# A change to a kernel

A Trainium2 kernel in raw Bass. Each change is traced through the code before it is run; then its result is given, and at the end why.

## The inputs

From the reference program:

~~~python
kernel_name = 'mk_gnn_resnorm_d4_gnn_r32_a93b61'
~~~

The reference program's inputs, by name, type and shape:

~~~text
x: float32 [3125, 256]
src: int32 [50000]
dst: int32 [50000]
edge_attr_50: float32 [50000, 50]
edge_type_2: int32 [50000]
edge_weight: float32 [50000]
L1_gnn_query: float32 [64, 256]
L1_gnn_gate_w1: float32 [512, 256]
L1_gnn_gate_b1: float32 [256]
L1_gnn_gate_w2: float32 [256, 256]
L1_gnn_gate_b2: float32 [256]
L1_gnn_W1: float32 [2, 768, 512]
L1_gnn_q1: float32 [512, 4]
L1_gnn_k1: float32 [512, 4]
L1_gnn_b1: float32 [512]
L1_gnn_W2: float32 [2, 512, 512]
L1_gnn_q2: float32 [512, 4]
L1_gnn_k2: float32 [512, 4]
L1_gnn_b2: float32 [512]
L1_gnn_W3: float32 [2, 512, 128]
L1_gnn_q3: float32 [128, 1]
L1_gnn_k3: float32 [128, 1]
L1_gnn_b3: float32 [128]
L1_gnn_proj_w: float32 [128, 256]
L1_gnn_proj_b: float32 [256]
L2_gnn_aw_W: float32 [256, 256]
L2_gnn_aw_b: float32 [256]
L2_gnn_m1_W: float32 [50, 256]
L2_gnn_m1_b: float32 [256]
L2_gnn_m2_W: float32 [256, 256]
L2_gnn_m2_b: float32 [256]
L2_gnn_o1_W: float32 [256, 256]
L2_gnn_o1_b: float32 [256]
L2_gnn_o2_W: float32 [256, 256]
L2_gnn_o2_b: float32 [256]
L3_gnn_W: float32 [256, 256]
L3_gnn_b: float32 [256]
~~~

## The kernel

This version passes the check below. Parts that the changes do not touch are left out, as marked.

~~~python
from contextlib import ExitStack
import numpy as np
import concourse.bass as bass
from concourse import mybir
F32 = mybir.dt.float32
I32 = mybir.dt.int32
ALU = mybir.AluOpType
ACT = mybir.ActivationFunctionType
AX = mybir.AxisListType
N, E, D = 3125, 50000, 256
P = 125
NT, ET = N // P, E // P
EC = 100
NEC = ET // EC
# ... lines 15 to 18 left out
G = 4
NG = NCH // G
STAGES = NG + 2
NCOL = (STAGES + 2) * G
LV = 6
U = 16
HF = 4
Q4 = U // HF
STEPS = ET + NT - 1
KS = -(-STEPS // U) * U
NODE_SHIFT = 0.5 / P - 0.5
T = 12
NS = KS // T
H4 = 4 * T
MW = 4 * P + 1
TWO_PI_HI, TWO_PI_LO = 6.28125, 0.0019353071795864769
# ... lines 35 to 40 stand in the diff
    for lv in range(LV):
        b = t // (1 << lv)
        masks[:, lv] = ((b[:, None] + 1 == b[None, :]) & (b[None, :] % 2 == 1))[:, None, :]
    ident = np.eye(128, dtype=np.float32)
    masks[:, LV] = ident[:, None, :]
    iota = np.broadcast_to(np.arange(512, dtype=np.float32), (128, 512))
# ... lines 47 to 52 left out
    return dict(c_masks=masks, c_heads=heads, c_ident=ident, c_iota=np.ascontiguousarray(iota), c_column=column, c_tri=tri,
                c_low=np.ascontiguousarray(tri.T))
class Mem:
# ... lines 56 to 64 left out
    def sb(self, name, shape, dt=F32):
        return self.ctx.enter_context(self.nc.sbuf_tensor(f"{self.phase}_{name}_sb", shape, dt))
    def ps(self, name, shape=(128, 512)):
        return self.ctx.enter_context(self.nc.psum_tensor(f"{self.phase}_{name}_ps", list(shape), F32))
    def sem(self, name):
        self.sems.append(self.nc.alloc_semaphore(f"{self.phase}_{name}"))
        return self.sems[-1]
EP, EF = 125, 400
SUBS = 4
WIN = 8
NF = 4
BATCH, NBATCH = 25, 5
SPLIT = 13
def layer0_list(nc, mem, dr, col, turns):
# ... lines 79 to 85 left out
    carry, fresh, rank, place, chunk = (mem.sb(n, [EP, EF]) for n in ("carry", "fresh", "rank", "place", "chunk"))
    planes = mem.sb("planes", [EP, 6, EF])
    offset, total, first = mem.sb("offset", [EP, 1]), mem.sb("total", [EP, 1]), mem.sb("first", [EP, 1])
# ... lines 89 to 93 left out
    NTB = BATCH * SUBS
# ... lines 95 to 108 left out
    vec = nc.vector
    half_rows = (SPLIT, BATCH - SPLIT)
    def pick_tiles(b):
        at = b * NTB
# ... lines 113 to 320 left out
    masks = mem.sb("masks", [128, LV + 1, G, 128])
# ... lines 322 to 344 left out
    vec = nc.vector
# ... lines 346 to 357 left out
            def load(group, q):
                rows = dr["rho"].rearrange("c r -> (c r)")[bass.ds(group * (G * R), G * R)]
                sp.dma_start(rb[q][:].rearrange("p g r -> p (g r)"), rows.partition_broadcast(128)).then_inc(
                    (sems["rb_in0"], sems["rb_in1"])[q], 16)
# ... lines 362 to 571 left out
    shape = [EC, NEC, P]
# ... lines 573 to 576 left out
    k["etile"] = mem.sb("k_etile", [1, KS + U], I32)
# ... lines 578 to 581 left out
    k["place"], k["value"] = mem.sb("k_place", [P, ET], I32), mem.sb("k_value", [P, ET, 2], I32)
    k["bucket"] = mem.sb("k_bucket", [1, KS], I32)
    k["q_row"] = mem.sb("k_q_row", [P, NT], I32)
    k["first"] = mem.sb("k_first", [EC, NEC], I32)
# ... lines 586 to 589 left out
    shape = [EC, NEC, P]
# ... lines 591 to 598 left out
    f = {n: mem.sb("f_" + n, shape) for n in ints}
# ... lines 600 to 617 left out
    landed, floats, counted, placed = (mem.sem("o_" + n) for n in ("landed", "floats", "counted", "placed"))
    stored, back, turned, copied = (mem.sem("o_" + n) for n in ("stored", "back", "turned", "copied"))
    member, summed, taken, cosine = (mem.sem("o_" + n) for n in ("member", "summed", "taken", "cosine"))
    local, ends_made, dl_turned, dl_copied, masked, mask_out = (mem.sem("o_" + n) for n in (
        "local", "ends_made", "dl_turned", "dl_copied", "masked", "mask_out"))
    vec = nc.vector
# ... lines 624 to 663 left out
            vec.memset(keep["etile"][:], 0)
# ... lines 665 to 669 left out
            vec.tensor_copy(keep["first"][:], f["dst"][:, :, 0])
# ... lines 671 to 763 left out
                    vec.tensor_copy(keep["etile"][0:1, 0:KS], ps[0:1, :]).then_inc(taken, 1)
# ... lines 765 to 873 left out
    return dict(pr=projection_buffers(mem, 6, 512, 4), gw1=mem.sb("gw1", [128, 4, D]), gw2=mem.sb("gw2", [128, 2, D]),
                gb1=mem.sb("gb1", [128, 2]), gb2=mem.sb("gb2", [128, 2]), gc=mem.sb("gc", [128, 2]),
                qc=mem.sb("qc", [128, 2]), qb=mem.sb("qb", [128, 2, P]), xb=mem.sb("xb", [P, 2, 512]),
                kb=mem.sb("kb", [P, 2, 8]))
def source_order(nc, mem, dr, keep, gate):
    src, tile, lane = mem.sb("src", [P, ET]), mem.sb("tile", [P, ET]), mem.sb("lane", [P, ET])
    hot, running = mem.sb("hot", [P, NT, ET]), mem.sb("running", [P, NT, ET])
    before, count, base = mem.sb("before", [P, NT]), mem.sb("count", [P, NT]), mem.sb("base", [P, NT])
    place, step = mem.sb("place", [P, ET]), mem.sb("step", [P, ET])
# ... lines 883 to 887 left out
    landed, blanked, cleared, counted, totals, spread, started, passed, listed = (mem.sem(n) for n in (
        "landed", "blanked", "cleared", "counted", "totals", "spread", "begun", "passed", "listed"))
# ... lines 890 to 892 left out
    vec, mm, pr = nc.vector, nc.tensor.matmul, gate["pr"]
# ... lines 894 to 1014 left out
            vec.scalar_tensor_tensor(keep["place"][:], place[:], float(KS), step[:], ALU.mult, ALU.add)
# ... lines 1016 to 1025 left out
def put_queries(nc, qe, keep, t, qsb, sem):
    nc.gpsimd.indirect_dma_start(
        out=qe, out_offset=bass.IndirectOffsetOnAxis(ap=keep["q_row"][:, t:t + 1], axis=0),
        in_=qsb[:, t].rearrange("p r h -> p (r h)"), in_offset=None).then_inc(sem, 16)
def node_tiles(nc, keep, first, count):
    _, tiles = nc.values_load_multi_w_load_instructions(keep["nk"][0:1, bass.ds(first, count)], engines=(mybir.EngineType.DVE,),
                                                        min_val=0, max_val=NT - 1)
    return tiles
def part_tiles(nc, keep, s, engine):
    parts = T // HF
# ... lines 1036 to 1048 stand in the diff
    first = mem.sb("first", [EC, NEC, 2, H])
    flat = agg[0:EC].rearrange("p t f -> p (t f)")
# ... lines 1051 to 1054 left out
    mk = mem.sb("mk", [HT, 3, MW])
    sel = mem.sb("sel", [P, 1, T // HF, HF, P])
# ... lines 1057 to 1059 left out
    hot = mem.sb("hot", [H4, 8 + T])
# ... lines 1061 to 1074 left out
    (landed, held, first_in, edge_in, spread, q_summed, q_taken, blank, cleared) = (nm(n) for n in (
        "landed", "held", "first_in", "edge_in", "spread", "q_summed", "q_taken", "blank", "cleared"))
    cut_made, cut_out = nm("cut_made"), [nm(f"cut_out{p}") for p in range(T // HF)]
    x_in, m_in = [nm(f"x{q}") for q in range(3)], [nm(f"m{q}") for q in range(3)]
    (scored, score_turned, ends_made, ends_listed, carried, carry_turned, ready, exped, grown_made, weights_turned,
     weights_made, mask_used, parted, acted, summed, added) = (nm(n) for n in (
         "scored", "score_turned", "ends_made", "ends_listed", "carried", "carry_turned", "ready", "exped", "grown_made",
# ... lines 1082 to 1087 stand in the diff
            for c in range(NEC):
                nc.gpsimd.indirect_dma_start(
                    out=first[:, c].rearrange("p r h -> p (r h)"), out_offset=None, in_=q_table,
                    in_offset=bass.IndirectOffsetOnAxis(ap=keep["first"][:, c:c + 1], axis=0)).then_inc(first_in, 16)
            for step in range(STEPS):
                q, j = step // T % 3, step % T
                if step >= 3 * T and step % HF == 0:
                    pool.wait_ge(summed, step - 2 * T + HF)
                nc.gpsimd.indirect_dma_start(
                    out=gx[:, q, j, :], out_offset=None, in_=table, in_offset=bass.IndirectOffsetOnAxis(
                        ap=keep["row_step"][:, step:step + 1], axis=0)).then_inc(x_in[q], 16)
        @block.sync
        def _(sp):
# ... lines 1101 to 1105 left out
            sp.dma_start(hot[:], dr["c_heads"]).then_inc(landed, 16)
            for q in range(3):
                sp.dma_start(mk[:, q, :], dr["masks"][q, 0:HT, :]).then_inc(m_in[q], 16)
# ... lines 1109 to 1131 stand in the diff
        def _(act):
            def weights(s):
                act.wait_ge(ready, s + 1)
                nc.scalar.activation(wexp[:], dw[:], ACT.Exp).then_inc(exped, 1)
            def scale(s, q):
                act.wait_ge(weights_made, s + 1)
                for j in range(T):
                    for h in range(H - 1 if j < shared * HF else H):
# ... lines 1140 to 1145 stand in the diff
                nc.scalar.copy(qs[:, :, h], psw[h % 2][0:P, 0:KS]).then_inc(q_taken, 1)
# ... lines 1147 to 1160 stand in the diff
                pe.wait_ge(scored, s + 1)
                pe.nop().then_inc(held, 1)
                nc.tensor.transpose(pst[0:HT, 0:P], al[:].rearrange("p h t -> p (h t)"), ident[0:P, 0:P]).then_inc(
# ... lines 1164 to 1185 left out
            def sums(s, q, p, together):
                n = s * T + p * HF
                for j in range(HF):
# ... lines 1189 to 1196 left out
                    for half in range(banks):
                        at = p * HF + j
# ... lines 1199 to 1215 left out
            list_ends(0)
# ... lines 1217 to 1223 stand in the diff
                    with pe.If(tiles[p] < NT):
                        sums(s, q, p, True)
                    with pe.If(tiles[p] > NT - 1):
                        sums(s, q, p, False)
                    if ahead:
                        if p == 0:
                            list_ends(s + 1)
                        elif p == 1:
                            turn_carry(s + 1)
                        else:
# ... lines 1234 to 1244 stand in the diff
            vec.memset(ones[:], 1.0)
# ... lines 1246 to 1253 stand in the diff
            for c in range(NEC):
                vec.tensor_copy(qedge[c][:, 0], first[:, c])
# ... lines 1256 to 1342 left out
            def add(n, b, tile, steps):
                dve.wait_ge(summed, n + steps + T)
                here = agg[:, bass.ds(tile, 1), 0:F].rearrange("p o (b f) -> p (o b) f", b=banks)
                vec.tensor_tensor(here, psa[b][0:P, :, 0:BF], here, ALU.add).then_inc(added, steps)
                dve.drain()
            def grow_and_add(n, tile, steps):
                dve.wait_ge(summed, n + steps + T)
                here = agg[:, bass.ds(tile, 1), 0:F].rearrange("p o f -> p (o f)")
                for h in range(H):
                    at, inside = h * (W + 1), h % (H // banks) * (W + 1)
# ... lines 1353 to 1356 left out
            def add_part(s, p, firsts):
                n = s * T + p * HF
                with dve.If(firsts[p] < NT):
                    if p:
                        add(n, p, firsts[p], HF)
                    else:
                        grow_and_add(n, firsts[0], HF)
                with dve.If(firsts[p] > NT - 1):
                    tiles = node_tiles(nc, keep, n, HF)
                    for j in range(HF):
                        if p or j:
# ... lines 1368 to 1374 stand in the diff
                hot_nodes(s, 1)
                firsts = last_head(s, q, 1, loads=True)
                add_part(s, 0, firsts)
                if ahead:
                    spread_over_tiles(s + 1)
                hot_nodes(s, 2)
                last_head(s, q, 2)
# ... lines 1382 to 1387 stand in the diff
                    grow(s + 1)
                    hot_nodes(s + 1, 0)
                add_part(s, 2, firsts)
                if ahead:
                    take_weights(s + 1, nxt)
                    last_head(s + 1, nxt, 0)
# ... lines 1394 to 1399 left out
            hot_nodes(0, 0)
# ... lines 1401 to 1411 stand in the diff
    return dict(stats=mem.sb("stats", [P, 6]), mv=mem.sb("mv", [P, 2]), var=mem.sb("var", [P, 1]),
# ... lines 1413 to 1415 left out
    vec = nc.vector
# ... lines 1417 to 1426 left out
    vec = nc.vector
# ... lines 1428 to 1433 left out
    return dict(blocks=blocks, width=width, heads=heads, outs=outs,
                w=mem.sb("w", [128, blocks, 2, width]), wt=mem.sb("wt", [128, outs, 2, blocks * 128]),
                qk=mem.sb("qk", [128, outs, 2, heads]), wk=mem.sb("wk", [128, blocks, 2, 2 * heads]),
                psx=[mem.ps(f"x{r}") for r in range(2)], psk=mem.ps("k"))
# ... lines 1438 to 1458 left out
def table_row(pr, xsb, r):
    H, W = pr["heads"], pr["width"] // pr["heads"]
# ... lines 1461 to 1464 left out
def nodes_gate(nc, mem, dr, keep, mt, gate):
    LAST, GN, RING = len(GROUPS) - 1, 4, 3
# ... lines 1467 to 1485 left out
    vec, mm = nc.vector, nc.tensor.matmul
# ... lines 1487 to 1647 left out
            def hidden(g):
                n = len(GROUPS[g]) * P
                act.wait_ge(gh_made, g + 1)
                for o in range(2):
                    last = nc.scalar.activation(ght[:, o, 0:n], psg[:, o, 0:n], ACT.Relu, bias=gc[:, o:o + 1])
                last.then_inc(ght_made, 1)
# ... lines 1654 to 1690 left out
            def scale(g):
                dve.wait_ge(rsd_made, g + 1)
                for t in GROUPS[g]:
                    last = vec.tensor_scalar(xn[:, t, :], xn[:, t, :], mv[:, t, 0:1], rsd[:, t:t + 1], ALU.subtract, ALU.mult)
                last.then_inc(x1_made, 1)
# ... lines 1696 to 1740 left out
def nodes_attend(nc, mem, dr, keep, agg, bias, names, width, heads, first):
    F, H = width, heads
    FW, RING, RAW, AHEAD = F + H, 3, 4, 3
# ... lines 1744 to 1758 left out
    vec, mm = nc.vector, nc.tensor.matmul
# ... lines 1760 to 1922 left out
def nodes_mix(nc, mem, dr, keep, agg):
    LAST, GN = len(GROUPS) - 1, 4
# ... lines 1925 to 1935 left out
    psu, psh, psi = mem.ps("u", [128, 2, 512]), mem.ps("h", [128, GN, D]), mem.ps("i")
# ... lines 1937 to 1940 left out
    x_in, grouped = mem.sem("x_in"), mem.sem("grouped")
    h2_out = [mem.sem(f"h2_out{q}") for q in range(2)]
    vec, mm = nc.vector, nc.tensor.matmul
# ... lines 1944 to 1947 left out
    with nc.Block() as block:
# ... lines 1949 to 2063 left out
        def _(dve):
# ... lines 2065 to 2110 left out
            def scale(g):
                dve.wait_ge(rsd_made, g + 1)
                for t in GROUPS[g]:
                    last = vec.tensor_scalar(xa[:, t, :], xb[:, t, :], mv[:, t, 0:1], rsd[:, t:t + 1], ALU.subtract, ALU.mult)
                last.then_inc(x2_made, 1)
# ... lines 2116 to 2133 left out
def quad_tiles(nc, keep, first, count, engine):
    _, values = nc.values_load_multi_w_load_instructions(
        keep["part"][:].rearrange("o s p -> o (s p)")[:, bass.ds(first, count)], engines=(engine,), min_val=0, max_val=NT,
        skip_runtime_bounds_check_because="parts are made on chip as tile numbers below NT, or NT")
# ... lines 2138 to 2171 stand in the diff
            for step in range(STEPS):
                j, n = step % HF, step // HF
                if j == 0 and n >= LAP:
                    pool.wait_ge(ms_made, n - LAP + 1)
                nc.gpsimd.indirect_dma_start(
                    out=gx[:, n % LAP, j, :], out_offset=None, in_=dr["h2"], in_offset=bass.IndirectOffsetOnAxis(
                        ap=keep["src_step"][:, step:step + 1], axis=0)).then_inc(x_in[n % LAP], 16)
        @block.sync
        def _(sp):
            for o in range(2):
                cols = slice(128 * o, 128 * o + 128)
                sp.dma_start(m1[64 * o:64 * o + 50, :], dr["L2_gnn_m1_W"][:, cols]).then_inc(landed, 16)
# ... lines 2184 to 2256 stand in the diff
        def _(act):
            def log(parts):
                for x, lg, _ in parts:
                    nc.scalar.activation(lg[:], x, ACT.Abs)
                act.drain()
                for x, lg, _ in parts:
                    nc.scalar.activation(lg[:], lg[:], ACT.Exp, scale=-1.0)
                act.drain()
                for x, lg, made in parts[::-1]:
                    nc.scalar.activation(lg[:], lg[:], ACT.Ln, scale=0.5, bias=half[0:lg.shape[0], :]).then_inc(made, 1)
# ... lines 2267 to 2305 stand in the diff
                    last = vec.tensor_tensor(here, ps3[0:P, j, :], here, ALU.add)
                    dve.drain()
                    return last
                with dve.If(tile < NT):
                    dve.wait_ge(summed, i * LAP + r + 1)
                    one(tile, 0)
                with dve.If(tile > NT - 1):
                    dve.wait_ge(summed, i * LAP + r + 1)
                    tiles = node_tiles(nc, keep, (i * LAP + r) * HF, HF)
                    for j in range(HF):
# ... lines 2316 to 2324 stand in the diff
                    if runs(i, r):
# ... lines 2326 to 2328 left out
            for q in range(2):
                vec.memset(ea[:, q], 1.0)
            vec.memset(half[:], 0.5)
            dve.drain()
            dve.nop().then_inc(ea_free, 1)
# ... lines 2334 to 2339 left out
def nodes_filter(nc, mem, dr, keep, agg):
    LAST, GN = len(GROUPS) - 1, 4
# ... lines 2342 to 2344 left out
    b1, half = mem.sb("b1", [128, 2]), mem.sb("half", [128, 1])
    b2, b3 = mem.sb("b2", [P, D]), mem.sb("b3", [P, D])
    ident = mem.sb("ident", [128, 128])
    at, lg, f1, h1 = (mem.sb(n, [128, 2, GN * P]) for n in ("at", "lg", "f1", "h1"))
    x3t, hs = mem.sb("x3t", [128, 2, GN * P]), mem.sb("hs", [P, 2, GN, D + 1])
    xr = mem.sb("xr", [P, NT, D])
    psa, psf = mem.ps("a", [128, 2, 512]), mem.ps("f", [128, 2, 512])
    pso, psh = mem.ps("o", [128, GN, D]), mem.ps("h", [128, GN, D])
    (landed, powered, blank, turned, at_made, hid, log_made, f1_made, h1_made, o_made, o_taken, var_made, rsd_made, x3_made,
     x3_turned, x3t_made, table, h3_made, x3_out, x_in) = (mem.sem(n) for n in (
         "landed", "powered", "blank", "turned", "at_made", "hid", "log_made", "f1_made", "h1_made", "o_made", "o_taken",
         "var_made", "rsd_made", "x3_made", "x3_turned", "x3t_made", "table", "h3_made", "x3_out", "x_in"))
    grouped = mem.sem("grouped")
    h3_out = [mem.sem(f"h3_out{q}") for q in range(2)]
    vec, mm = nc.vector, nc.tensor.matmul
# ... lines 2360 to 2407 left out
            def hidden(g):
                n = len(GROUPS[g]) * P
                pe.wait_ge(at_made, g + 1)
                if g:
                    pe.wait_ge(f1_made, g)
                for o in range(2):
                    for b in range(2):
                        last = mm(psf[:, o, 0:n], w1[:, b, 128 * o:128 * o + 128], at[:, b, 0:n], start=(b == 0), stop=(b == 1))
                last.then_inc(hid, 1)
# ... lines 2417 to 2525 left out
            def scale(g):
                dve.wait_ge(rsd_made, g + 1)
                for t in GROUPS[g]:
                    last = vec.tensor_scalar(xr[:, t, :], xr[:, t, :], mv[:, t, 0:1], rsd[:, t:t + 1], ALU.subtract, ALU.mult)
                last.then_inc(x3_made, 1)
# ... lines 2531 to 2554 left out
def source_mean(nc, mem, dr, keep, agg):
    W, RING = D + 1, 4
    HALVES = STEPS // HF
    TURNS, LEFT = divmod(HALVES, RING)
    gx = mem.sb("gx", [P, RING, HF, W])
    grouped = mem.sb("grouped", [P, KS, 2], I32)
    lane, sel = mem.sb("lane", [P, KS]), mem.sb("sel", [P, 2, HF, P])
# ... lines 2562 to 2566 left out
    listed, landed, x3_in, sel_made, summed, added, var_made, root_made, made, done = (mem.sem(n) for n in (
        "listed", "landed", "x3_in", "sel_made", "summed", "added", "var_made", "root_made", "made", "done"))
    x_in = [mem.sem(f"x{q}") for q in range(RING)]
    vec = nc.vector
# ... lines 2571 to 2573 left out
    with nc.Block() as block:
# ... lines 2575 to 2615 left out
        def _(dve):
# ... lines 2617 to 2664 left out
            for t in range(NT):
                last = vec.tensor_scalar(res[:, t, :], x3[:, t, :], mv[:, t, 0:1], root[:, t:t + 1], ALU.subtract, ALU.mult)
                if t % GROUP == GROUP - 1:
                    last.then_inc(made, 1)
def build(nc, dr):
    for name, shape in (("rho", (NCOL, R)), ("ends", (ET,)), ("masks", (NS, H4, MW)), ("x0", (N, D)), ("x1", (N, D)),
                        ("x2", (N, D)), ("x3", (N, D)), ("xw", (2 * N, 520)), ("xw1", (2 * N, 130)), ("q", (N, 8)),
                        ("q1", (N, 2)), ("qe", (E + N, 8)), ("qe1", (E + N, 2)), ("h1", (N, 512)), ("h2", (N, D)),
# ... lines 2673 to 2678 stand in the diff
    with phase("keep") as keeper:
# ... lines 2680 to 2687 left out
        keep = edge_lists(keeper)
# ... lines 2689 to 2733 left out
    dr = {n: nc.dram_tensor("in_" + n, a.shape, mybir.dt.from_np(a.dtype), kind="ExternalInput").ap()
          for n, a in arrays.items()}
# ... lines 2736 to 2739 left out
~~~

## The check

Each version is built for the chip and then run in the instruction-level simulator with its race detector on. The run must end, and the outputs must be finite and agree with the reference within bounds. A version can fail by a data race, a semaphore race, a deadlock, NaN or inf, wrong values, a read of memory that it has not written, or a refusal by the build. The simulator fills memory that was never written with NaN and refuses most reads of bytes that still belong to an earlier tile.

## Change 1, to the kernel above

~~~diff
--- before.py
+++ after.py
@@ -35,6 +35,10 @@
 ROUND = 12582912.0
 PI_SAFE = 3.1415925
 BIG = 1.0e30
+LAP = 7
+STORED = 3
+PAIRS = STEPS // (LAP * HF) * 2
+PEEL = 6
 def host_constants():
     t = np.arange(R) % K
     masks = np.zeros((128, LV + 1, G, 128), np.float32)
@@ -1036,13 +1040,105 @@
     _, values = nc.values_load_multi_w_load_instructions(
         keep["part"][:].rearrange("o s p -> o (s p)")[:, bass.ds(s * parts, parts)], engines=(engine,), min_val=0, max_val=NT)
     return values
+FRING = 6
+def filter_buffers(mem):
+    P2 = 2 * P
+    fl = dict(ea=mem.sb("f_ea", [64, 3, P2]), m1=mem.sb("f_m1", [64, D]), m2=mem.sb("f_m2", [128, 2, D]), mb=mem.sb("f_mb", [P, D]),
+              half=mem.sb("f_half", [128, 1]), lgh=[mem.sb(f"f_lgh{q}", [128, 2 * P2]) for q in range(2)],
+              h1=[mem.sb(f"f_h{q}", [128, 2 * P2]) for q in range(2)], lgf=[mem.sb(f"f_lgf{q}", [P, 2 * D]) for q in range(2)],
+              f2=[mem.sb(f"f_f{q}", [P, 2 * D]) for q in range(FRING)], psh=[mem.ps(f"f_h{q}") for q in range(2)],
+              psf=mem.ps("f_f"))
+    fl.update({n: mem.sem("f_" + n) for n in ("landed", "ea_free", "hid", "log1", "h1_made", "filt", "f2_made", "log2", "f_made")})
+    fl["e_in"] = [mem.sem(f"f_e{q}") for q in range(3)]
+    fl["out"] = [mem.sem(f"f_out{q}") for q in range(FRING)]
+    return fl
+def pair_runs(i, c):
+    return not isinstance(i, int) or 0 <= c < PAIRS
+def filter_weights(sp, fl, dr):
+    sp.dma_start(fl["m1"][0:50, :], dr["L2_gnn_m1_W"]).then_inc(fl["landed"], 16)
+    sp.dma_start(fl["m1"][50:51, :], dr["L2_gnn_m1_b"].rearrange("(o c) -> o c", o=1)).then_inc(fl["landed"], 16)
+    sp.dma_start(fl["m2"][:], dr["L2_gnn_m2_W"].rearrange("(b p) o -> p b o", p=128)).then_inc(fl["landed"], 16)
+    sp.dma_start(fl["mb"][:], dr["L2_gnn_m2_b"].partition_broadcast(P)).then_inc(fl["landed"], 16)
+def filter_load(nc, sp, fl, dr, keep, i, c):
+    if pair_runs(i, c):
+        if c >= 3:
+            sp.wait_ge(fl["hid"], i * PEEL + c - 2)
+        first = i * (PEEL // 2 * LAP * HF) + c // 2 * (LAP * HF) + STORED * HF + c % 2 * 2
+        for j in range(2):
+            tile = sp.value_load(keep["etile"][0:1, bass.ds(first + j, 1)], min_val=0, max_val=ET - 1)
+            sp.dma_start(fl["ea"][0:50, c % 3, j * P:(j + 1) * P], dr["ea_t"][:, bass.ds(tile * P, P)]).then_inc(fl["e_in"][c % 3], 16)
+def filter_store(sp, fl, dr, i, c):
+    if pair_runs(i, c):
+        sp.wait_ge(fl["f_made"], i * PEEL + c + 1)
+        sp.dma_start(dr["wf"][:, bass.ds((i * PEEL + c) * (2 * D), 2 * D)], fl["f2"][c % FRING][:]).then_inc(
+            fl["out"][c % FRING], 16)
+def filter_products(nc, pe, fl, i, c):
+    mm, P2 = nc.tensor.matmul, 2 * P
+    if pair_runs(i, c):
+        pe.wait_ge(fl["e_in"][c % 3], i * (32 * PEEL // 3) + 32 * (c // 3 + 1))
+        if c >= 2:
+            pe.wait_ge(fl["h1_made"], i * PEEL + c - 1)
+        for o in range(2):
+            last = mm(fl["psh"][c % 2][:, o * P2:(o + 1) * P2], fl["m1"][0:51, 128 * o:128 * o + 128], fl["ea"][0:51, c % 3, :],
+                      start=True, stop=True)
+        last.then_inc(fl["hid"], 1)
+    u = c - 2
+    if pair_runs(i, u):
+        pe.wait_ge(fl["h1_made"], i * PEEL + u + 1)
+        if u >= 1:
+            pe.wait_ge(fl["f2_made"], i * PEEL + u)
+        for j in range(2):
+            for b in range(2):
+                last = mm(fl["psf"][0:P, j * D:(j + 1) * D], fl["h1"][u % 2][:, b * P2 + j * P:b * P2 + j * P + P], fl["m2"][:, b, :],
+                          start=(b == 0), stop=(b == 1))
+        last.then_inc(fl["filt"], 1)
+def filter_logs(nc, act, fl, i, c):
+    parts = []
+    u = c - 1
+    if pair_runs(i, u):
+        act.wait_ge(fl["hid"], i * PEEL + u + 1)
+        parts.append((fl["psh"][u % 2][:, 0:4 * P], fl["lgh"][u % 2], fl["log1"]))
+    u = c - 4
+    if pair_runs(i, u):
+        act.wait_ge(fl["f2_made"], i * PEEL + u + 1)
+        parts.append((fl["f2"][u % FRING][:], fl["lgf"][u % 2], fl["log2"]))
+    if not parts:
+        return
+    for x, lg, _ in parts:
+        nc.scalar.activation(lg[:], x, ACT.Abs)
+    act.drain()
+    for _, lg, _ in parts:
+        nc.scalar.activation(lg[:], lg[:], ACT.Exp, scale=-1.0)
+    act.drain()
+    for _, lg, made in parts:
+        nc.scalar.activation(lg[:], lg[:], ACT.Ln, scale=0.5, bias=fl["half"][0:lg.shape[0], :]).then_inc(made, 1)
+def filter_sides(nc, dve, fl, i, c):
+    vec = nc.vector
+    u = c - 2
+    if pair_runs(i, u):
+        dve.wait_ge(fl["log1"], i * PEEL + u + 1)
+        if u >= 2:
+            dve.wait_ge(fl["filt"], i * PEEL + u - 1)
+        vec.scalar_tensor_tensor(fl["h1"][u % 2][:], fl["psh"][u % 2][:, 0:4 * P], 0.0, fl["lgh"][u % 2][:], ALU.max,
+                                 ALU.add).then_inc(fl["h1_made"], 1)
+    u = c - 3
+    if pair_runs(i, u):
+        dve.wait_ge(fl["filt"], i * PEEL + u + 1)
+        if u >= FRING:
+            dve.wait_ge(fl["out"][u % FRING], i * (16 * PEEL // FRING) + 16 * (u // FRING))
+        vec.tensor_tensor(fl["f2"][u % FRING][:].rearrange("p (j f) -> p j f", j=2), fl["psf"][0:P, :].rearrange("p (j f) -> p j f", j=2),
+                          fl["mb"][:].unsqueeze(1).broadcast_to([P, 2, D]), ALU.add).then_inc(fl["f2_made"], 1)
+    u = c - 5
+    if pair_runs(i, u):
+        dve.wait_ge(fl["log2"], i * PEEL + u + 1)
+        here = fl["f2"][u % FRING][:]
+        vec.scalar_tensor_tensor(here, here, 0.0, fl["lgf"][u % 2][:], ALU.max, ALU.add).then_inc(fl["f_made"], 1)
 def attention(nc, mem, dr, keep, agg, heads, width, layer):
     H, W = heads, width // heads
     F, HT, PART = H * (W + 1), heads * T, P * 2 * heads
     table, q_table, qe = (dr[n if H == 4 else n + "1"] for n in ("xw", "q", "qe"))
     shared = 2 if H == 4 else 0
     banks = 2 if H == 4 else 1
-    turn = 6 if H == 4 else 3
     BF = F // banks
     gx = mem.sb("gx", [P, 3, T, F + H])
     qs = mem.sb("qs", [P, KS, H])
@@ -1082,6 +1178,7 @@
          "weights_turned", "weights_made", "mask_used", "parted", "acted", "summed", "added"))
     vec, mm = nc.vector, nc.tensor.matmul
     PARTS = T // HF
+    fl = filter_buffers(mem) if H == 1 else None
     with nc.Block() as block:
         @block.gpsimd
         def _(pool):
@@ -1109,23 +1206,41 @@
             edges = qe[0:E, :].rearrange("(c p l) s -> c p (l s)", p=EC, l=P)
             for c in range(NEC):
                 sp.dma_start(flat[:, c * PART:(c + 1) * PART], edges[c]).then_inc(edge_in, 16)
-            def store_cuts(s):
+            def next_mask(s, q):
+                sp.wait_ge(mask_used, s + 1)
+                sp.dma_start(mk[:, q, :], dr["masks"][bass.ds(s + 3, 1), 0:HT, :].rearrange(
+                    "o p c -> p (o c)")).then_inc(m_in[q], 16)
+            def block_with_filters(s, q, i, c, last=False):
+                filter_load(nc, sp, fl, dr, keep, i, c + 2)
                 for p in range(PARTS):
                     sp.wait_ge(cut_made, s * PARTS + p + 1)
                     sp.dma_start(dr["hots"][:, bass.ds((s * T + p * HF) * P, HF * P)], cuts[:, p].rearrange("p j n -> p (j n)")).then_inc(
                         cut_out[p], 16)
-            with sp.Fori(0, NS // 3 - 1) as i:
-                for q in range(3):
-                    sp.wait_ge(mask_used, 3 * i + q + 1)
-                    sp.dma_start(mk[:, q, :], dr["masks"][bass.ds(3 * i + q + 3, 1), 0:HT, :].rearrange(
-                        "o p c -> p (o c)")).then_inc(m_in[q], 16)
-                    if H == 1:
-                        store_cuts(3 * i + q)
+                    if p == 0 and not last:
+                        next_mask(s, q)
+                filter_store(sp, fl, dr, i, c - 6)
             if H == 1:
-                for s in range(NS - 3, NS):
-                    store_cuts(s)
+                filter_weights(sp, fl, dr)
+                sp.wait_ge(fl["ea_free"], 1)
+                for c in range(2):
+                    filter_load(nc, sp, fl, dr, keep, 0, c)
+                for s in range(PEEL):
+                    block_with_filters(s, s % 3, 0, s)
+                with sp.Fori(0, NS // PEEL - 2) as i:
+                    for q in range(PEEL):
+                        block_with_filters(i * PEEL + PEEL + q, q % 3, i, PEEL + q)
+                for s in range(NS - PEEL, NS):
+                    block_with_filters(s, s % 3, 0, s, s + 3 >= NS)
+                for c in range(NS, PAIRS + 6):
+                    filter_store(sp, fl, dr, 0, c - 6)
                 for p in range(PARTS):
                     sp.wait_ge(cut_out[p], 16 * (NS + 1))
+                for q in range(FRING):
+                    sp.wait_ge(fl["out"][q], 16 * len(range(q, PAIRS, FRING)))
+            else:
+                with sp.Fori(0, NS // 3 - 1) as i:
+                    for q in range(3):
+                        next_mask(3 * i + q, q)
             for q in range(3):
                 sp.wait_ge(m_in[q], 16 * (NS // 3))
         @block.scalar
@@ -1140,6 +1255,8 @@
                         here = gx[:, q, j, h * (W + 1):(h + 1) * (W + 1)]
                         last = nc.scalar.activation(here, here, ACT.Copy, scale=wt[q][:, h, j:j + 1])
                     last.then_inc(acted, 1)
+            if H == 1:
+                nc.scalar.preload_act_table_set("natural_log_exp_and_others")
             act.wait_ge(blank, 1)
             for h in range(H):
                 act.wait_ge(q_summed, h + 1)
@@ -1147,14 +1264,28 @@
             nc.scalar.activation(agg[:, 0:spread_tiles, 0:F], zero[:].unsqueeze(2).broadcast_to([P, spread_tiles, F]),
                                  ACT.Copy).then_inc(cleared, 1)
             weights(0)
-            with act.Fori(0, NS // 3 - 1) as i:
+            def block_with_filters(s, q, i, c, last=False):
+                scale(s, q)
+                if not last:
+                    weights(s + 1)
+                filter_logs(nc, act, fl, i, c)
+            if H == 1:
+                for s in range(PEEL):
+                    block_with_filters(s, s % 3, 0, s)
+                with act.Fori(0, NS // PEEL - 2) as i:
+                    for q in range(PEEL):
+                        block_with_filters(i * PEEL + PEEL + q, q % 3, i, PEEL + q)
+                for s in range(NS - PEEL, NS):
+                    block_with_filters(s, s % 3, 0, s, s == NS - 1)
+            else:
+                with act.Fori(0, NS // 3 - 1) as i:
+                    for q in range(3):
+                        scale(3 * i + q, q)
+                        weights(3 * i + q + 1)
                 for q in range(3):
-                    scale(3 * i + q, q)
-                    weights(3 * i + q + 1)
-            for q in range(3):
-                scale(NS - 3 + q, q)
-                if q < 2:
-                    weights(NS - 2 + q)
+                    scale(NS - 3 + q, q)
+                    if q < 2:
+                        weights(NS - 2 + q)
         @block.tensor
         def _(pe):
             def turn_scores(s):
@@ -1217,7 +1348,7 @@
             turn_carry(0)
             turn_weights(0, 0)
             turn_scores(1)
-            def block_of(s, q, ahead):
+            def block_of(s, q, ahead, filters=None):
                 tiles = part_tiles(nc, keep, s, mybir.EngineType.PE)
                 for p in range(PARTS):
                     pe.wait_ge(parted, s * PARTS + p + 1)
@@ -1234,11 +1365,23 @@
                             turn_weights(s + 1, (q + 1) % 3)
                 if ahead > 1:
                     turn_scores(s + 2)
-            with pe.Fori(0, NS // 3 - 1) as i:
+                if filters is not None:
+                    filter_products(nc, pe, fl, filters[0], filters[1])
+            if H == 1:
+                pe.wait_ge(fl["landed"], 16 * 4)
+                for s in range(PEEL):
+                    block_of(s, s % 3, 2, (0, s))
+                with pe.Fori(0, NS // PEEL - 2) as i:
+                    for q in range(PEEL):
+                        block_of(i * PEEL + PEEL + q, q % 3, 2, (i, PEEL + q))
+                for s in range(NS - PEEL, NS):
+                    block_of(s, s % 3, min(2, NS - 1 - s), (0, s))
+            else:
+                with pe.Fori(0, NS // 3 - 1) as i:
+                    for q in range(3):
+                        block_of(3 * i + q, q, 2)
                 for q in range(3):
-                    block_of(3 * i + q, q, 2)
-            for q in range(3):
-                block_of(NS - 3 + q, q, 2 - q)
+                    block_of(NS - 3 + q, q, 2 - q)
         @block.vector
         def _(dve):
             dve.wait_ge(landed, 48)
@@ -1246,8 +1389,13 @@
             vec.memset(zero[:], 0.0)
             vec.memset(state_f[:, 0:1], -BIG)
             vec.memset(state_b[:], -BIG)
+            if H == 1:
+                vec.memset(fl["ea"][:], 1.0)
+                vec.memset(fl["half"][:], 0.5)
             dve.drain()
             dve.nop().then_inc(blank, 1)
+            if H == 1:
+                dve.nop().then_inc(fl["ea_free"], 1)
             vec.memset(agg[:, spread_tiles:NT + 1, 0:F], 0.0)
             dve.wait_ge(first_in, 16 * NEC)
             dve.wait_ge(edge_in, 16 * NEC)
@@ -1368,7 +1516,7 @@
                             add(n + j, (p + j) % 3, tiles[j], 1)
                         else:
                             grow_and_add(n, tiles[0], 1)
-            def block_of(s, i, q, ahead):
+            def block_of(s, i, q, ahead, filters=None):
                 nxt, later = (q + 1) % 3, (q + 2) % 3
                 if ahead:
                     spread_in_tiles(s + 1, nxt, i + (q + 1) // 3 + 1)
@@ -1382,6 +1530,8 @@
                 add_part(s, 1, firsts)
                 if ahead:
                     shift(s + 1, nxt)
+                if filters is not None:
+                    filter_sides(nc, dve, fl, filters[0], filters[1])
                 if ahead > 1:
                     score(s + 2, later, i + (q + 2) // 3 + 1)
                 if ahead:
@@ -1401,11 +1551,21 @@
             take_weights(0, 0)
             last_head(0, 0, 0)
             dve.wait_ge(cleared, 1)
-            with dve.Fori(0, NS // turn - 1) as i:
-                for q in range(turn):
-                    block_of(turn * i + q, i * (turn // 3) + q // 3, q % 3, 2)
-            for s in range(NS - turn, NS):
-                block_of(s, s // 3, s % 3, min(2, NS - 1 - s))
+            if H == 1:
+                dve.wait_ge(fl["landed"], 16 * 4)
+                for s in range(PEEL):
+                    block_of(s, s // 3, s % 3, 2, (0, s))
+                with dve.Fori(0, NS // PEEL - 2) as i:
+                    for q in range(PEEL):
+                        block_of(i * PEEL + PEEL + q, i * (PEEL // 3) + (PEEL + q) // 3, q % 3, 2, (i, PEEL + q))
+                for s in range(NS - PEEL, NS):
+                    block_of(s, s // 3, s % 3, min(2, NS - 1 - s), (0, s))
+            else:
+                with dve.Fori(0, NS // PEEL - 1) as i:
+                    for q in range(PEEL):
+                        block_of(PEEL * i + q, i * (PEEL // 3) + q // 3, q % 3, 2)
+                for s in range(NS - PEEL, NS):
+                    block_of(s, s // 3, s % 3, min(2, NS - 1 - s))
 def rows(ap, t, base=0):
     return ap[bass.ds(t * P + base, P), :]
 def norm_buffers(mem):
@@ -2138,34 +2298,45 @@
     return values
 def filter_sum(nc, mem, dr, keep, agg):
     C4 = HF * P
-    LAP = 4
     QUADS = STEPS // HF
-    LOOPS = (QUADS - 6) // LAP
+    MADE = LAP - 1
+    LOOPS = QUADS // LAP - 1
+    TOTAL = QUADS - QUADS // LAP
+    MS = [0, 1, 0, 1, 0, 1, 2]
     gx = mem.sb("gx", [P, LAP, HF, D])
     ea = mem.sb("ea", [128, 2, HF, P])
     m1, m2, mb = mem.sb("m1", [128, 128]), mem.sb("m2", [128, 2, D]), mem.sb("mb", [P, D])
     half = mem.sb("half", [128, 1])
     lg1, h1 = ([mem.sb(f"{n}{q}", [128, 2, C4]) for q in range(2)] for n in ("lg1", "h1"))
-    f2, lg2, ms = ([mem.sb(f"{n}{q}", [P, HF, D]) for q in range(2)] for n in ("f2", "lg2", "ms"))
-    sel = mem.sb("sel", [P, 2, HF, P])
+    f2, lg2 = ([mem.sb(f"{n}{q}", [P, HF, D]) for q in range(2)] for n in ("f2", "lg2"))
+    ms = [mem.sb(f"ms{q}", [P, HF, D]) for q in range(3)]
+    wf = mem.sb("wf", [P, HF, D])
+    sel = mem.sb("sel", [P, LAP, HF, P])
     ps1, ps2, ps3 = [mem.ps(f"1{q}", [128, 2, 512]) for q in range(2)], mem.ps("2", [128, HF, D]), mem.ps("3", [128, HF, D])
     (landed, ea_free, hid, log1_made, h1_made, filt, f2_made, log2_made, ms_made,
      summed, added) = (mem.sem(n) for n in (
          "landed", "ea_free", "hid", "log1_made", "h1_made", "filt", "f2_made", "log2_made", "ms_made",
          "summed", "added"))
-    x_in = [mem.sem(f"x{q}") for q in range(LAP)]
-    e_in, hot_in = ([mem.sem(f"{n}{q}") for q in range(2)] for n in ("e", "hot"))
+    w_in = mem.sem("w_in")
+    x_in, hot_in = ([mem.sem(f"{n}{q}") for q in range(LAP)] for n in ("x", "hot"))
+    e_in = [mem.sem(f"e{q}") for q in range(2)]
     vec, mm = nc.vector, nc.tensor.matmul
     def runs(i, r):
         return not isinstance(i, int) or 0 <= LAP * i + r < QUADS
-    def later(i, r, first):
-        return not isinstance(i, int) or LAP * i + r >= first
+    def computed(i, k):
+        return not isinstance(i, int) or 0 <= MADE * i + k < TOTAL
+    def later(i, k, first):
+        return not isinstance(i, int) or MADE * i + k >= first
+    def place(k):
+        return k // MADE * LAP + k % MADE + (k % MADE >= STORED)
     def laps(engine, lap):
         lap(-1, LAP)
         with engine.Fori(0, LOOPS) as i:
             lap(i, LAP)
         for i in range(LOOPS, -(-QUADS // LAP)):
             lap(i, min(LAP, QUADS - i * LAP))
+    def made_in(count):
+        return [(r, r - (r > STORED)) for r in range(count)]
     with nc.Block() as block:
         @block.gpsimd
         def _(pool):
@@ -2184,73 +2355,86 @@
                 sp.dma_start(m1[64 * o + 50:64 * o + 51, :], dr["L2_gnn_m1_b"].rearrange("(o c) -> o c", o=1)[:, cols]).then_inc(landed, 16)
             sp.dma_start(m2[:], dr["L2_gnn_m2_W"].rearrange("(b p) o -> p b o", p=128)).then_inc(landed, 16)
             sp.dma_start(mb[:], dr["L2_gnn_m2_b"].partition_broadcast(P)).then_inc(landed, 16)
-            def load(i, r):
-                if runs(i, r):
-                    if later(i, r, 2):
-                        sp.wait_ge(hid, i * LAP + r - 1)
+            def load(i, k):
+                if computed(i, k):
+                    _, tiles = nc.values_load_multi_w_load_instructions(
+                        keep["etile"][0:1, bass.ds((i * LAP + place(k)) * HF, HF)], engines=(mybir.EngineType.SP,), min_val=0,
+                        max_val=ET - 1, skip_runtime_bounds_check_because="edge tiles are made on chip within 0 and ET - 1")
+                    if later(i, k, 2):
+                        sp.wait_ge(hid, i * MADE + k - 1)
                     for j in range(HF):
-                        tile = sp.value_load(keep["etile"][0:1, bass.ds((i * LAP + r) * HF + j, 1)], min_val=0, max_val=ET - 1)
                         for o in range(2):
-                            sp.dma_start(ea[64 * o:64 * o + 50, r % 2, j, :], dr["ea_t"][:, bass.ds(tile * P, P)]).then_inc(e_in[r % 2], 16)
+                            sp.dma_start(ea[64 * o:64 * o + 50, k % 2, j, :], dr["ea_t"][:, bass.ds(tiles[j] * P, P)]).then_inc(e_in[k % 2], 16)
             def load_hots(i, r):
                 if runs(i, r):
-                    if later(i, r, 2):
-                        sp.wait_ge(summed, i * LAP + r - 1)
-                    sp.dma_start(sel[:, r % 2].rearrange("p j n -> p (j n)"), dr["hots"][:, bass.ds((i * LAP + r) * (HF * P), HF * P)]).then_inc(
-                        hot_in[r % 2], 16)
+                    if not isinstance(i, int) or i * LAP + r >= LAP:
+                        sp.wait_ge(summed, i * LAP + r - LAP + 1)
+                    sp.dma_start(sel[:, r % LAP].rearrange("p j n -> p (j n)"), dr["hots"][:, bass.ds((i * LAP + r) * (HF * P), HF * P)]).then_inc(
+                        hot_in[r % LAP], 16)
+            def load_made(i):
+                if runs(i, STORED):
+                    if not isinstance(i, int) or i:
+                        sp.wait_ge(ms_made, i * LAP + STORED + 1 - LAP)
+                    sp.dma_start(wf[:].rearrange("p j f -> p (j f)"), dr["wf"][:, bass.ds(i * (HF * D), HF * D)]).then_inc(w_in, 16)
             def lap(i, count):
-                for r in range(count):
-                    load(i, r + 5)
-                    load_hots(i, r + 2)
+                for r, k in made_in(count):
+                    if r == STORED:
+                        load_made(i + 1)
+                    else:
+                        load(i, k + 5)
+                    load_hots(i, r + 4)
             sp.wait_ge(ea_free, 1)
-            load(-1, 4)
             laps(sp, lap)
             for q in range(2):
-                sp.wait_ge(e_in[q], 32 * HF * (QUADS // 2))
-                sp.wait_ge(hot_in[q], 16 * (QUADS // 2))
+                sp.wait_ge(e_in[q], 32 * HF * len(range(q, TOTAL, 2)))
+            for q in range(LAP):
+                sp.wait_ge(hot_in[q], 16 * len(range(q, QUADS, LAP)))
+            sp.wait_ge(w_in, 16 * (PAIRS // 2))
         @block.tensor
         def _(pe):
-            def hidden(i, r):
-                if runs(i, r):
-                    pe.wait_ge(e_in[r % 2], i * (LAP // 2 * 32 * HF) + (r // 2 + 1) * (32 * HF))
-                    if later(i, r, 2):
-                        pe.wait_ge(h1_made, i * LAP + r - 1)
+            def hidden(i, k):
+                if computed(i, k):
+                    pe.wait_ge(e_in[k % 2], i * (MADE // 2 * 32 * HF) + (k // 2 + 1) * (32 * HF))
+                    if later(i, k, 2):
+                        pe.wait_ge(h1_made, i * MADE + k - 1)
                     for o in range(2):
-                        last = mm(ps1[r % 2][:, o, 0:C4], m1[64 * o:64 * o + 51, :],
-                                  ea[64 * o:64 * o + 51, r % 2].rearrange("p j e -> p (j e)"), start=True, stop=True)
+                        last = mm(ps1[k % 2][:, o, 0:C4], m1[64 * o:64 * o + 51, :],
+                                  ea[64 * o:64 * o + 51, k % 2].rearrange("p j e -> p (j e)"), start=True, stop=True)
                     last.then_inc(hid, 1)
-            def filters(i, r):
-                if runs(i, r):
-                    pe.wait_ge(h1_made, i * LAP + r + 1)
-                    if later(i, r, 1):
-                        pe.wait_ge(f2_made, i * LAP + r)
+            def filters(i, k):
+                if computed(i, k):
+                    pe.wait_ge(h1_made, i * MADE + k + 1)
+                    if later(i, k, 1):
+                        pe.wait_ge(f2_made, i * MADE + k)
                     for j in range(HF):
                         for b in range(2):
-                            last = mm(ps2[0:P, j, :], h1[r % 2][:, b, j * P:j * P + P], m2[:, b, :], start=(b == 0), stop=(b == 1))
+                            last = mm(ps2[0:P, j, :], h1[k % 2][:, b, j * P:j * P + P], m2[:, b, :], start=(b == 0), stop=(b == 1))
                     last.then_inc(filt, 1)
             def sums(i, r, tile):
                 def ready():
                     pe.wait_ge(ms_made, i * LAP + r + 1)
                     pe.wait_ge(added, i * LAP + r + 1)
-                    pe.wait_ge(hot_in[r % 2], i * (LAP // 2 * 16) + (r // 2 + 1) * 16)
+                    pe.wait_ge(hot_in[r], i * 16 + 16)
                 with pe.If(tile < NT):
                     ready()
                     for j in range(HF):
-                        last = mm(ps3[0:P, 0, :], sel[:, r % 2, j, :], ms[r % 2][:, j, :], start=(j == 0), stop=(j == HF - 1))
+                        last = mm(ps3[0:P, 0, :], sel[:, r, j, :], ms[MS[r]][:, j, :], start=(j == 0), stop=(j == HF - 1))
                     last.then_inc(summed, 1)
                 with pe.If(tile > NT - 1):
                     ready()
                     for j in range(HF):
-                        last = mm(ps3[0:P, j, :], sel[:, r % 2, j, :], ms[r % 2][:, j, :], start=True, stop=True)
+                        last = mm(ps3[0:P, j, :], sel[:, r, j, :], ms[MS[r]][:, j, :], start=True, stop=True)
                     last.then_inc(summed, 1)
             def lap(i, count):
                 if runs(i, 0):
                     tiles = quad_tiles(nc, keep, i * LAP, count, mybir.EngineType.PE)
-                for r in range(count):
-                    hidden(i, r + 4)
+                for r, k in made_in(count):
+                    if r != STORED:
+                        hidden(i, k + 4)
                     if runs(i, r):
                         sums(i, r, tiles[r])
-                    filters(i, r + 3)
+                    if r != STORED:
+                        filters(i, k + 3)
             pe.wait_ge(landed, 16 * 6)
             laps(pe, lap)
         @block.scalar
@@ -2267,39 +2451,47 @@
             hidden = [(ps1[q][:, :, 0:C4], lg1[q], log1_made) for q in range(2)]
             filters = [(f2[q][:], lg2[q], log2_made) for q in range(2)]
             def lap(i, count):
-                for r in range(count):
+                for r, k in made_in(count):
+                    if r == STORED:
+                        continue
                     parts = []
-                    if runs(i, r + 1):
-                        act.wait_ge(f2_made, i * LAP + r + 2)
-                        parts.append(filters[(r + 1) % 2])
-                    if runs(i, r + 3):
-                        act.wait_ge(hid, i * LAP + r + 4)
-                        parts.append(hidden[(r + 3) % 2])
+                    if computed(i, k + 1):
+                        act.wait_ge(f2_made, i * MADE + k + 2)
+                        parts.append(filters[(k + 1) % 2])
+                    if computed(i, k + 3):
+                        act.wait_ge(hid, i * MADE + k + 4)
+                        parts.append(hidden[(k + 3) % 2])
                     log(parts)
             nc.scalar.preload_act_table_set("natural_log_exp_and_others")
             act.wait_ge(ea_free, 1)
             laps(act, lap)
         @block.vector
         def _(dve):
-            def make_h1(i, r):
-                if runs(i, r):
-                    dve.wait_ge(log1_made, i * LAP + r + 1)
-                    if later(i, r, 2):
-                        dve.wait_ge(filt, i * LAP + r - 1)
-                    vec.scalar_tensor_tensor(h1[r % 2][:], ps1[r % 2][:, :, 0:C4], 0.0, lg1[r % 2][:], ALU.max, ALU.add).then_inc(
+            def make_h1(i, k):
+                if computed(i, k):
+                    dve.wait_ge(log1_made, i * MADE + k + 1)
+                    if later(i, k, 2):
+                        dve.wait_ge(filt, i * MADE + k - 1)
+                    vec.scalar_tensor_tensor(h1[k % 2][:], ps1[k % 2][:, :, 0:C4], 0.0, lg1[k % 2][:], ALU.max, ALU.add).then_inc(
                         h1_made, 1)
-            def make_f2(i, r):
-                if runs(i, r):
-                    dve.wait_ge(filt, i * LAP + r + 1)
-                    vec.tensor_tensor(f2[r % 2][:], ps2[0:P], mb[:].unsqueeze(1).broadcast_to([P, HF, D]), ALU.add).then_inc(
+            def make_f2(i, k):
+                if computed(i, k):
+                    dve.wait_ge(filt, i * MADE + k + 1)
+                    vec.tensor_tensor(f2[k % 2][:], ps2[0:P], mb[:].unsqueeze(1).broadcast_to([P, HF, D]), ALU.add).then_inc(
                         f2_made, 1)
             def products(i, r):
                 if runs(i, r):
-                    dve.wait_ge(log2_made, i * LAP + r + 1)
-                    vec.scalar_tensor_tensor(f2[r % 2][:], f2[r % 2][:], 0.0, lg2[r % 2][:], ALU.max, ALU.add)
-                    dve.drain()
-                    dve.wait_ge(x_in[r % LAP], i * (16 * HF) + (r // LAP + 1) * (16 * HF))
-                    vec.tensor_tensor(ms[r % 2][:], f2[r % 2][:], gx[:, r % LAP], ALU.mult).then_inc(ms_made, 1)
+                    at, k = r % LAP, r // LAP * MADE + r % LAP - (r % LAP > STORED)
+                    if at == STORED:
+                        dve.wait_ge(w_in, i * 16 + 16)
+                        made = wf
+                    else:
+                        dve.wait_ge(log2_made, i * MADE + k + 1)
+                        made = f2[k % 2]
+                        vec.scalar_tensor_tensor(made[:], made[:], 0.0, lg2[k % 2][:], ALU.max, ALU.add)
+                        dve.drain()
+                    dve.wait_ge(x_in[at], i * (16 * HF) + (r // LAP + 1) * (16 * HF))
+                    vec.tensor_tensor(ms[MS[at]][:], made[:], gx[:, at], ALU.mult).then_inc(ms_made, 1)
             def add(i, r, tile):
                 def one(to, j):
                     here = agg[:, bass.ds(to, 1), 0:D].rearrange("p o f -> p (o f)")
@@ -2316,9 +2508,10 @@
                         one(tiles[j], j)
                 dve.nop().then_inc(added, 1)
             def lap(i, count):
-                for r in range(count):
-                    make_f2(i, r + 2)
-                    make_h1(i, r + 3)
+                for r, k in made_in(count):
+                    if r != STORED:
+                        make_f2(i, k + 2)
+                        make_h1(i, k + 3)
                     if r == 0 and runs(i, 0):
                         tiles = quad_tiles(nc, keep, i * LAP, count, mybir.EngineType.DVE)
                     products(i, r + 1)
@@ -2673,6 +2866,7 @@
                         ("h3", (N, D + 1))):
         dr[name] = nc.dram_tensor("scratch_" + name, shape, F32, kind="Internal").ap()
     dr["hots"] = nc.dram_tensor("scratch_hots", (P, KS * P), F32, kind="Internal").ap()
+    dr["wf"] = nc.dram_tensor("scratch_wf", (P, PAIRS * 2 * D), F32, kind="Internal").ap()
     dr["grouped"] = nc.dram_tensor("scratch_grouped", (P * KS, 2), I32, kind="Internal").ap()
     def phase(name):
         return Mem(nc, name)
~~~

### Trace

1. Hunks in order.
 - Constants: `LAP = 7`, `STORED = 3`, `PAIRS = STEPS // (LAP * HF) * 2`, `PEEL = 6`.
 - `filter_buffers` and helpers: new SBUF `ea` (3 slots), `m1`, `m2`, `mb`, `half`, `lgh`, `h1`, `lgf`, `f2` (6 slots); PSUM `psh` x2 and `psf`; semaphores `e_in[3]`, `out[6]`, `landed`, `ea_free`, `hid`, `log1`, `h1_made`, `filt`, `f2_made`, `log2`, `f_made`.
 - `attention`, H == 1: SP gains loads and stores, ACT gains logs, PE gains products, DVE gains sides. Loops become peel 6, Fori 4 times, tail 6.
 - `filter_sum`: lap of 7, six computed quads plus one read from `dr["wf"]`, `sel` ring of 7, `ms` ring of 3, index `k` beside `r`.
 - `build`: DRAM `wf` of P by PAIRS*512.

2. Numbers. NT = 25, ET = 400, STEPS = 424, KS = 432, NS = 36. PAIRS = 424 // 28 * 2 = 30. QUADS = 106, MADE = 6, LOOPS = 14, TOTAL = 106 - 15 = 91. The attention Fori has i = 0..3 and s = 6i + 6 + q, with c = 6 + q, so i*PEEL + c = s.

3. Do the pairs name the right steps? `first` for pair c is (c//2)*28 + 12 + (c%2)*2, and i adds 84 per 6 pairs. Pairs 0 and 1 cover steps 12..15, which is quad 3 = `STORED`. Pairs 28 and 29 cover 404..407, quad 101 = 14*7 + 3. `wf` columns for quad i start at i*1024, which is two pairs of 512. These agree.

4. `e_in` counts: each pair adds two DMAs of 16, or 32, to slot c%3. PE waits i*64 + 32*(c//3 + 1). For pair 8 as i=0, c=8 that is 96, its third use of slot 2. For pair 14 as i=1, c=8 it is 160, the fifth use. Slot reuse: the load of pair c waits `hid` >= c - 2, so the matmul of pair c-3 has finished. Closed by `sp.wait_ge(fl["hid"], i * PEEL + c - 2)`.

5. Does the load run past PAIRS? Inside Fori `pair_runs` is always true. At i=3, q=4 and 5, `filter_load(..., i, c + 2)` handles pairs 18+12 = 30 and 31, outside 0..29. `first` is 432 and 434; `etile` has KS + U = 448 entries, cleared by `vec.memset(keep["etile"][:], 0)`, so tile 0 is read in bounds. The `hid` waits are 28 and 29, which are reached. However, no printed line waits for these four DMAs: the SP tail waits for `cut_out`, `out` and `m_in` only. They may overlap the end of the phase. What the phase end does with memory and semaphores is in lines left out, so this is an open second suspicion.

6. `psh` and `h1`: hidden of pair c waits `h1_made` >= c-1, after pair c-2 was consumed from the bank. The DVE write of `h1[u%2]` waits `filt` >= u-1, so products of pair u-2 are done. In the loop u = 4..9, so the `u >= 2` test always holds. `psf`: pair u waits `f2_made` >= u; in the loop u = 4..9 and the test `u >= 1` holds. These close.

7. Logs: ACT in block s handles `log1` of pair s-1 and `log2` of pair s-4. `lgf[u%2]` of pair u is overwritten for pair u+2 after `f2_made` >= u+3. DVE makes f2 of pair u+2 in block u+5, just before the u-side `f_made` op of that block (c-5 = u). ACT could then write `lgf` in block u+6 once `f2_made` reaches u+3, while the `f_made` op of pair u is only next in the DVE queue. Is that ordered? ACT's block u+6 first runs `scale` and `filter_logs` also waits for `hid`; ACT waits `weights_made` for s = u+6, which DVE gives in `take_weights` at the end of its block u+5, after `filter_sides`. That orders it, and completion on the strict FIFO of VectorE follows issue. `lgh` has `h1_made` of pair u-2 issued in DVE block u, before `weights_made` for ACT block u+1. Closed.

8. The `f2` ring: does DVE wait before it overwrites a slot that a store reads? The write is guarded by
 `if u >= FRING:` then `dve.wait_ge(fl["out"][u % FRING], i * (16 * PEEL // FRING) + 16 * (u // FRING))`, where u = c - 3 is the Python offset, not the pair number.
 - Peel, s = 3..5: pairs 0..2, first use, no wait needed.
 - Fori i=0, c=6..8: u = 3..5, pairs 3..5, first use, no wait needed.
 - Fori i=0, c=9..11: u = 6..8, pairs 6..8, wait 16 on `out[0..2]`. Correct.
 - Fori i=1, c=6: u = 3, but the pair is 9. Slot 3 holds pair 3. The test 3 >= 6 is false when the code is traced, so no wait is emitted. The same holds for u = 4, 5 (pairs 10, 11), and for i = 2, 3.
 - Tail, i=0, c=30: u = 27, wait 16*4 on `out[3]`. Correct.

9. Does anything else order the store of pair 3 before this write? The store is issued in SP block 9 by `filter_store(..., c - 6)`, reading `f2[3]`, and raises `out[3]`. The overwrite by pair 9 is in DVE block 12. The only other printed waits on `out` are at SP's very end. DVE's `filt` and `f2_made` chain comes from PE, ACT and DVE, none of which waits on `out`. A later SP store raises `cut_out`; if DVE waits for that (the lines making the cuts are left out), it would show a later DMA of the same queue complete. The Trainium skill's page "DMA: Bandwidth & Descriptors" states that completion is not FIFO per issuing engine and that only the full semaphore count means all data landed. So that would order the issue of the store and not its read of `f2[3]`.

10. `filter_sum` counts. Load of k waits `hid` >= k-1 for two slots. `e_in` step per lap is 3*128. `place(10)` with i=-1 is 12 - 7 = 5, the quad of computed index 4. `sel` ring: quad n waits `summed` >= n-6, the use of n-7. `wf` reload waits `ms_made` >= 7i - 3, after quad 7(i-1)+3. Final `e_in` waits use TOTAL = 91, or 46 and 45 uses; `hot_in` uses QUADS; `w_in` is 16*15. The tail lap i=14 has count 7 and i=15 count 1. All agree.

11. Space: per partition the new set is about 32 KiB plus three PSUM banks; the full totals sit in lines left out and cannot be formed. Operands are legal: `psh` takes 500 columns and `psf` 512, each within one bank, and DMA touches no PSUM.

12. Weighing: the missing `out` wait is present on every schedule, for slots 3, 4 and 5 in each Fori trip after the first, and is met at DVE block 12. The unawaited loads of pairs 30 and 31 come later. The forecast is a data race on `f_f3`: the DMA read for `wf` of pair 3 against the VectorE write of pair 9. The doubt is whether the race detector accepts an order through later DMAs of the same queue.

Verdict before the run: it fails with a data race (chance of passing: 12 in 100).

### Result

The version failed with a semaphore race.

~~~text
SemaphoreRace: Pool (I-39179) clears semaphore 144:sum3_f_e0 from 352 to 0 but is not ordered after these increments of it, which may then land after it:
  SP (I-28196) (incremented it to 336)
  SP (I-28216) (incremented it to 352)
~~~

## Trying a fix

Step 5 found this fault. `sum3_f_e0` is `e_in[0]`: the ten real pairs of slot 0 bring it to 320, and pair 30's two SP loads to 336 and 352. Nothing awaits these before Pool clears it. Pair 31 leaves `e_in[1]` equally unawaited.

~~~diff
--- before.py
+++ after.py
@@ -1238,4 +1238,6 @@
                 for q in range(FRING):
                     sp.wait_ge(fl["out"][q], 16 * len(range(q, PAIRS, FRING)))
+                for q in range(3):
+                    sp.wait_ge(fl["e_in"][q], 32 * len(range(q, NS - PEEL + 2, 3)))
             else:
                 with sp.Fori(0, NS // 3 - 1) as i:
~~~

SP issues loads for pairs 0 to 31, so the three slots end at 352, 352 and 320, exactly the new counts. Their `hid` waits of 28 and 29 are met, so no deadlock should follow. No memory is added. The `f2` ring of step 8 raised no report before this late clear, which suggests that its order is accepted. The main risk is a fault in `filter_sum`, which the failure may have hidden. Chance of passing: 82 in 100.

The patched version stopped with an error in the simulator.

~~~text
ValueError: sem-ge-reg wait on semaphore #109 (filter_summed) compares with register SP_tmp_41790 = -2, which the hardware reads as unsigned 4294967294. A wait value must be between 0 and 2147483647.
~~~

### A second try, on top of the first

The semaphore race is gone; a second fault, which it hid, now shows in `filter_sum`. In `lap`, SP calls `load_hots(i, r + 4)`. Inside the Fori `i` is no Python int, so `load_hots` always emits `sp.wait_ge(summed, i * LAP + r - LAP + 1)`. The first trip has `i` = 0, and its first call passes 4: 0 + 4 - 7 + 1 = -2, the value in `SP_tmp_41790`. The next call would give -1, and the one after it 0. The change's new ring of `LAP` slots set this off in the edited wait line. The count must never be negative nor below the slot's last use. Raising a negative offset to 0 supplies both within one expression. The printed loop waits on `hid`, `ms_made`, `filt`, `h1_made` and `f2_made` all start at 0 or more.

~~~diff
--- before.py
+++ after.py
@@ -2371,5 +2371,5 @@
                 if runs(i, r):
                     if not isinstance(i, int) or i * LAP + r >= LAP:
-                        sp.wait_ge(summed, i * LAP + r - LAP + 1)
+                        sp.wait_ge(summed, i * LAP + max(r - LAP + 1, 0))
                     sp.dma_start(sel[:, r % LAP].rearrange("p j n -> p (j n)"), dr["hots"][:, bass.ds((i * LAP + r) * (HF * P), HF * P)]).then_inc(
                         hot_in[r % LAP], 16)
~~~

Only the calls with 4 and 5 change, from 7i - 2 and 7i - 1 to 7i, so slot reuse stays guarded. Quad 7i - 1 has its hots and edge tiles already issued when SP waits for 7i: the previous lap loads them. PE can therefore sum it, and no cycle of waits forms. Counts and space stay as they were. The run stopped early in `filter_sum`, so a later race or a wrong value there remains the risk. Chance of passing: 83 in 100.

The patched version passed the check.

The run confirms both waits: the race on `f_e0` and the negative count are gone, and no fault follows (not run on a chip). The second patch cures its fault with more order than needed: in trips after the first, and in the lap with `i` = 14, the `load_hots` calls with 4 and 5 wait for up to two more sums. The added waits for `e_in[1]` and `e_in[2]` were not tested alone.

## Why change 1 failed

The first rule comes from the message: a clear has to be ordered after every earlier increment of its semaphore. Inside `Fori`, `pair_runs` is true for any `i` that is no Python integer, so `PAIRS` does not stop the lookahead. Before the change there was no `e_in` in attention. The Trainium skill's page "DMA: Bandwidth & Descriptors" makes only the full count proof of landing. Six further blocks follow these loads, so a late landing on a chip is improbable (not run).

The second rule comes from the second message: a wait value held in a register is read as unsigned, so a negative one asks for a count that is never reached. Before the change `load_hots` waited for `i * LAP + r - 1`, and inside the loop its `r` was at least 2, which kept the count positive. The guard `later` dropped the wait only for integer laps.

The trace in hindsight. Step 5 found the first cause: pairs 30 and 31, four DMAs, and no wait in the SP tail. It then left it as "an open second suspicion". It never carried slot 0 to its totals, 352 raised against 320 awaited, which would have settled it.

Step 10 missed the second fault. It stated the `sel` wait as "quad n waits `summed` >= n-6" and closed with "All agree", without putting in quad 4, the first that the loop loads.

Step 12 ranked step 8's ring wait first and called it present "on every schedule". The arithmetic holds: in the loop, `if u >= FRING:` is false for u = 3, 4, 5, so pairs 9 to 11 and their successors get no `out` wait. Yet the patched version leaves those `filter_sides` lines alone and passed, so the checker finds an order there.

Step 9 dismissed the likely one too soon. Within one ring a later packet's write comes after an earlier packet's read. The `hots` stores and the `wf` stores both span 125 partitions on SP's queue, so a wait for a later `cut_out` can show that the read of `f2[3]` is over. VectorE likely waits for one before it writes a slot of `cuts` again, but the lines that make the cuts are left out, so this is inferred. Step 9 is also wrong that DVE never waits on `out`: `filter_sides` does so for slots 0 to 2, though those waits cover only stores issued before the one in question.

To carry over. When a load with lookahead stands in a runtime loop and its bounds guard tests only Python integers, compute the first and the last trip's index: no wait value may be negative, and the total increments of each semaphore that SP's loads raise have to be covered by a wait before it is cleared.
